# A change to a kernel

A Trainium2 kernel in raw Bass. Each change is traced through the code before it is run; then its result is given, and at the end why.

## The inputs

The reference program's inputs, by name, type and shape:

~~~text
x: float32 [32, 128, 128]
ctx_1024: float32 [32, 128, 128]
L0_xattn_Wq: float32 [128, 128]
L0_xattn_Wk: float32 [128, 128]
L0_xattn_Wv: float32 [128, 128]
L0_xattn_Wo: float32 [128, 128]
L0_ffn_norm_weight: float32 [128]
L0_ffn_router_w: float32 [8, 128]
L0_ffn_sw1: float32 [128, 512]
L0_ffn_sb1: float32 [512]
L0_ffn_sw2: float32 [512, 128]
L0_ffn_sb2: float32 [128]
L0_ffn_ew1: float32 [8, 128, 512]
L0_ffn_eb1: float32 [8, 512]
L0_ffn_ew2: float32 [8, 512, 128]
L0_ffn_eb2: float32 [8, 128]
L1_xattn_w_q: float32 [128, 128]
L1_xattn_w_k: float32 [128, 128]
L1_xattn_w_v: float32 [128, 128]
L1_xattn_w_o: float32 [128, 128]
L1_ffn_Wg: float32 [8, 128]
L1_ffn_ln_scale: float32 [8, 128]
L1_ffn_ln_bias: float32 [8, 128]
L1_ffn_W1: float32 [8, 128, 32]
L1_ffn_b1: float32 [8, 32]
L1_ffn_W2: float32 [8, 32, 128]
L1_ffn_b2: float32 [8, 128]
~~~

## The kernel

This version passes the check below. Parts that the changes do not touch are left out, as marked.

~~~python
from contextlib import ExitStack
import numpy as np
import concourse.bass as bass
from concourse import mybir
P = 128
B = 32
H, D = 16, 8
BLK = 8
GB = 4
G = B // GB
GT = GB * P
E0, HID = 8, 512
NE = E0 + 1
# ... lines 14 to 20 stand in the diff
EARLY_STATS = 22
V_COLS = 2 * (D + 1)
V_HALF = BLK * V_COLS + D + 1
Q_TERMS = (0, 0, 0, 1, 1, 2)
K_TERMS = (0, 1, 2, 0, 1, 0)
TILE = P // 2
SCORE_ROWS = TILE - 2
STACKS = 2 * len(Q_TERMS)
MAX_ROWS = 2 * 2 * BLK
CHUNK = 4
HALF = B // 2
HBLK = (2 * HALF * P + E0 * (P - 1)) // P
HCHUNK = -(-HBLK // CHUNK)
HSLOT = HCHUNK * CHUNK
NBLK, NCHUNK, NSLOT = 2 * HBLK, 2 * HCHUNK, 2 * HSLOT
CHUNKS_IN = 3
CHUNKS_OUT = 2
SCALE = float(1.0 / np.sqrt(np.float32(D)))
EPS_LN, EPS_RMS, EPS_TOP = 1e-5, 1e-8, 1e-6
ALU = mybir.AluOpType
ACT = mybir.ActivationFunctionType
F32 = mybir.dt.float32
BF16 = mybir.dt.bfloat16
F32R = mybir.dt.float32r
U32 = mybir.dt.uint32
AX = mybir.AxisListType.X
def wait(eng, sem, value):
    if not (isinstance(value, int) and value <= 0):
        eng.wait_ge(sem, value)
def slot_of(k):
    return k // HBLK * HSLOT + k % HBLK
def chunk_blocks(c):
    first = c // HCHUNK * HBLK
    return first + CHUNK * (c % HCHUNK), first + min(CHUNK * (c % HCHUNK + 1), HBLK)
class Stage:
    pass
class Kernel:
    def __init__(self, nc, ins, out):
        self.nc, self.ins, self.out = nc, ins, out
        self.ctx = ExitStack()
        self.open_sems = []
    def sb(self, name, shape, dtype=F32):
        return self.ctx.enter_context(self.nc.sbuf_tensor(name, shape, dtype))
    def sem(self, name):
        self.open_sems.append(self.nc.alloc_semaphore(name=name))
        return self.open_sems[-1]
    def renew_semaphores(self):
        self.nc.clear_and_free_semaphores(self.open_sems)
        self.open_sems = []
        self.nc.all_engine_barrier()
    def sems(self, prefix, names):
        return {n: self.sem(f"{prefix}_{n}") for n in names.split()}
    def build(self):
        nc = self.nc
        with self.ctx:
            self.x = self.sb("x", [P, B, P])
            sc = self.sb("scratch", [P, 8 * GT])[:]
            self.c_in = sc[:, 0:2 * GT].rearrange("p (r n) -> p r n", r=2)
            self.cT = sc[:, 2 * GT:4 * GT].rearrange("p (r n) -> p r n", r=2)
            self.xT = sc[:, 4 * GT:6 * GT].rearrange("p (r n) -> p r n", r=2)
            self.xn = sc[:, 6 * GT:7 * GT]
            self.hat = sc[:, 7 * GT:8 * GT]
            self.x_norm = sc.rearrange("p (b t) -> p b t", b=B)
            self.temp = self.sb("temp", [P, 8, GT])
# ... lines 85 to 88 left out
            self.q_stack = self.sb("q_stack", [P, SLOTS, BLK * GT], BF16)
            self.k_stack = self.sb("k_stack", [P, SLOTS, BLK * GT], BF16)
            self.one_rows = self.sb("one_rows", [P, 2], BF16)
            self.nmT = self.sb("nmT", [MAX_ROWS, 2, P], BF16)
# ... lines 93 to 95 left out
            self.xs = nc.dram_tensor("xs", (NSLOT * P, P), F32)
# ... lines 97 to 113 left out
    def consts(self):
# ... lines 115 to 118 left out
        with nc.Block() as block:
            @block.gpsimd
            def _(pool):
# ... lines 122 to 129 left out
                nc.gpsimd.tensor_tensor(pair[:], self.ident[:, SCORE_ROWS:TILE], self.ident[:, TILE + SCORE_ROWS:P],
# ... lines 131 to 162 left out
    def attention(self, l):
        nc, ps = self.nc, self.psum
        rope = l == 0
        s = self.sems(f"a{l}", """w_in stats mv veps rstd xn xn_tr c_tr xT cT mm_q mm_k v_mm
            t1_q t2_q rot_q t1_k t2_k rot_k high_q high_k rest_q rest_k mid_q mid_k low_q low_k v_out
            zeroed p1 negmax nm_zero split_high split nm_tr nm_out
            p2 exps v_zero v_st pv u_out u_tr den y y_tr yT o_mm x_add routed0 routed""")
        x_in = [self.sem(f"a{l}_x_in{g}") for g in range(G)]
        c_in = [self.sem(f"a{l}_c_in{r}") for r in range(2)]
        stacked = [self.sem(f"a{l}_stacked{r}") for r in range(SLOTS)]
        gathered = [self.sem(f"a{l}_gathered{r}") for r in range(YG)]
        nm_sent = [self.sem(f"a{l}_nm_sent{r}") for r in range(2)]
        cleared = [self.sem(f"a{l}_cleared{r}") for r in range(SLOTS)] if l == 0 else None
        C_AT, V_AT, K_AT, Q_AT, X_AT = (-4, -1, -2, 0, -2) if rope else (-4, -1, -2, 4, 2)
        STAT_AT, NORM_AT = (-9, -4) if rope else (-6, -1)
        HIGH_AT = 3 if rope else 1
        MID_AT = 4 if rope else 2
        LATE = 22 if rope else 26
        GATHER = 20
        FIRST = -17
        with ExitStack() as local:
            def sb(name, shape, dtype=F32):
                return local.enter_context(nc.sbuf_tensor(f"a{l}_{name}", shape, dtype))
            v_all = sb("v", [P, B, P])
            parts = [sb(f"{n}_parts", [P, 2, 3, GT], BF16) for n in "qk"]
            q_stack, k_stack, nmT = self.q_stack, self.k_stack, self.nmT
# ... lines 189 to 192 left out
            negmax = sb("negmax", [P, 2, 2, BLK])
# ... lines 194 to 196 left out
            v_par = v_st[:].rearrange("p r (n x) -> p r n x", n=2)[:, :, :, 0:BLK * V_COLS]
            v_heads = v_par.rearrange("p r n (m c) -> p r n m c", c=V_COLS)
            u = sb("u", [P, 2, P])
            rden = sb("rden", [P, BLK, 2])
            y = sb("y", [P, P])
            yT = sb("yT", [P, P])
            yg = sb("yg", [P, YG, 2, P]) if l == 1 else None
            t2 = [sb(f"t2_{n}", [P, GT]) for n in "qk"] if rope else None
            rot = [sb(f"rot_{n}", [P, GT]) for n in "qk"] if rope else None
            rest = [sb(f"rest_{n}", [P, GT]) for n in "qk"]
            if l == 1:
                self.ffn1_buffers(sb)
            w_q, w_qs, w_k, w_ks, w_v, w_o = (self.attn_w[:, n] for n in range(6))
            weights = ((w_q, w_qs), (w_k, w_ks))
            cos4 = self.rope_t[:, 0:1].to_broadcast([P, GB, P])
            sin4 = self.rope_t[:, 1:2].to_broadcast([P, GB, P])
            pt = self.temp[:].rearrange("p (r h a) (b t) -> p r h a b t", r=2, h=2, b=4)
            P1_BANK, P2_BANK, A_BANK, B_BANK, PV_BANK, TAIL_BANK = 0, 2, 4, 5, 6, 7
            nm_psum = ps[:, PV_BANK].bitcast(BF16)[:, 4 * P:5 * P]
            sums = ps[:, TAIL_BANK, 0:2 * P].rearrange("p (m c) -> p m c", c=32)[:, :, 0:V_COLS].rearrange(
                "p m (n d) -> p m n d", n=2)
            y_heads = y[:].rearrange("p (n m d) -> p m n d", n=2, m=BLK)
            zero_word = self.zero[:].to_broadcast([P, BLK * GT // 2])
            one_word = self.one_rows[:].bitcast(F32).to_broadcast([P, BLK * GT // 2])
            qk = "qk"
            def four(ap):
                return ap.rearrange("p (b t) -> p b t", b=GB)
            def at(t, offset, first=0):
                g, j = (t - offset) // GB + 2, (t - offset) % GB
                return g if j == first and 0 <= g < G else None
            def p1_bank(b, unit):
                return A_BANK if b >= LATE and unit == 1 else P1_BANK
            def ring(g):
                return g % SLOTS, g // SLOTS + 1
            with nc.Block() as block:
                @block.sync
                def _(sp):
                    def load_c(g):
                        wait(sp, s["c_tr"], g - 1)
                        sp.dma_start(four(self.c_in[:, g % 2]), self.ins["ctx"][:, bass.ts(g, GB)],
                                     ).then_inc(c_in[g % 2], 16)
                    if l == 0:
                        sp.dma_start(self.x[:, 0:GB], self.ins["x"][:, 0:GB]).then_inc(x_in[0], 16)
                    load_c(0)
                    sp.dma_start(self.attn_w[:], self.ins[f"attn_w{l}"]).then_inc(s["w_in"], 16)
                    if rope:
                        sp.dma_start(self.rope_t[:], self.ins["rope"]).then_inc(s["w_in"], 16)
                    load_c(1)
                    if l == 1:
                        self.ffn1_load(sp)
                    if l == 0:
                        for g in range(1, G):
                            sp.dma_start(self.x[:, bass.ts(g, GB)], self.ins["x"][:, bass.ts(g, GB)],
                                         ).then_inc(x_in[g], 16)
                    def stack(g, w, part):
                        slot = g % SLOTS
                        sp.wait_ge(s[("high_", "mid_", "low_")[part] + qk[w]], g + 1)
                        if part == 0 and w == 1:
                            if l == 0:
                                sp.wait_ge(cleared[slot], 2)
                            wait(sp, s["p2"], 2 * GB * (g - SLOTS + 1))
                        for t in range(len(Q_TERMS)):
                            if (Q_TERMS, K_TERMS)[w][t] != part:
# ... lines 260 to 271 stand in the diff
                def _(pool):
                    nc.gpsimd.memset(nm_cols[:], 0.0).then_inc(s["nm_zero"], 1)
                    nc.gpsimd.memset(v_st[:], 0.0).then_inc(s["v_zero"], 1)
                    pool.wait_ge(s["v_zero"], 1)
                    pool.wait_ge(s["nm_zero"], 1)
                    for r in range(2):
                        nc.gpsimd.memset(v_heads[:, r, :, :, D:D + 1], 1.0).then_inc(s["v_st"], 1)
                    def gather(b):
                        wait(pool, s["routed"], b - HALF - YG + 1)
                        for n in range(2):
                            pool.indirect_dma_start(yg[:, b % YG, n], None, self.ys[:],
                                                    bass.IndirectOffsetOnAxis(self.slots[:, b, n:n + 1], 0),
                                                    ).then_inc(gathered[b % YG], 16)
                    def inverse_std(g):
                        pool.wait_ge(s["mv"], GB * (g + 1))
                        nc.gpsimd.tensor_scalar(veps[:, g % 2], mv[:, g % 2, :, 1], EPS_LN, None, ALU.add).then_inc(s["veps"], 1)
                        pool.wait_ge(s["veps"], g + 1)
                        wait(pool, s["xn"], 2 * (g - 1))
                        nc.gpsimd.tensor_tensor(rstd[:, g % 2], veps[:, g % 2], self.half[:, 0:GB], ALU.pow).then_inc(s["rstd"], 1)
                    def rotate(w, g):
                        n = qk[w]
                        pool.wait_ge(s["t1_" + n], g + 1)
                        pool.wait_ge(s["t2_" + n], g + 1)
                        nc.gpsimd.tensor_tensor(rot[w][:], rot[w][:], t2[w][:], ALU.add).then_inc(s["rot_" + n], 1)
                    def remainder(w, g):
                        n = qk[w]
                        pool.wait_ge(s["high_" + n], g + 1)
                        wait(pool, s["low_" + n], g)
                        nc.gpsimd.tensor_tensor(rest[w][:], rot[w][:], parts[w][:, g % 2, 0], ALU.subtract,
                                                ).then_inc(s["rest_" + n], 1)
                    def low(w, g):
                        n = qk[w]
                        pool.wait_ge(s["mid_" + n], g + 1)
                        nc.gpsimd.tensor_tensor(parts[w][:, g % 2, 2], rest[w][:], parts[w][:, g % 2, 1], ALU.subtract,
                                                ).then_inc(s["low_" + n], 1)
                    def values(b):
                        pool.wait_ge(s["v_out"], b // GB + 1)
                        if b == 0:
                            pool.wait_ge(s["v_st"], 2)
                        wait(pool, s["pv"], 2 * (b - 1))
                        nc.gpsimd.tensor_copy(v_heads[:, b % 2, :, :, 0:D],
                                              v_all[:, b].rearrange("p (n m d) -> p n m d", n=2, d=D),
                                              ).then_inc(s["v_st"], 1)
                    def split(b):
                        r = b % 2
                        pool.wait_ge(s["negmax"], 2 * b + 2)
                        wait(pool, s["nm_tr"], b - 1)
                        nc.gpsimd.tensor_copy(nm_parts[:, r, :, 0], negmax[:, r]).then_inc(s["split_high"], 1)
                        pool.wait_ge(s["split_high"], b + 1)
# ... lines 321 to 327 stand in the diff
                        if 0 <= t - 2 < B:
                            values(t - 2)
                        for w, offset in ((1, K_AT), (0, Q_AT)):
                            g = at(t, offset + 2)
                            if rope and g is not None:
                                rotate(w, g)
                            g = at(t, offset + HIGH_AT)
                            if rope and g is not None:
                                remainder(w, g)
                            g = at(t, offset + MID_AT)
                            if g is not None:
                                low(w, g)
                        g = at(t, STAT_AT + 3)
                        if g is not None:
                            inverse_std(g)
                        if l == 1 and HALF <= t + GATHER < B:
                            gather(t + GATHER)
                        if l == 1 and t == 0:
                            self.ffn1_weights_pool(pool)
                    if l == 0:
                        self.inverse_scales(pool, 0)
                        self.inverse_scales(pool, 1)
                    if l == 1:
                        self.ffn1_pool(pool)
                @block.scalar
                def _(act):
                    def copy_c(g):
                        act.wait_ge(s["c_tr"], g + 1)
                        wait(act, s["v_mm"], g - 1)
                        wait(act, s["mm_k"], (2 if rope else 1) * (g - 1))
                        nc.scalar.activation(self.cT[:, g % 2], ps[:, B_BANK], ACT.Copy).then_inc(s["cT"], 1)
                    def copy_x(g):
                        act.wait_ge(s["xn_tr"], g + 1)
                        wait(act, s["mm_q"], (2 if rope else 1) * (g - 1))
                        nc.scalar.activation(self.xT[:, g % 2], ps[:, B_BANK], ACT.Copy).then_inc(s["xT"], 1)
                    def copy_v(g):
                        act.wait_ge(s["v_mm"], g + 1)
                        nc.scalar.activation(v_all[:, bass.ts(g, GB)], four(ps[:, B_BANK]), ACT.Copy).then_inc(s["v_out"], 1)
                    def high(w, g):
                        n = qk[w]
                        act.wait_ge(s[("rot_" if rope else "mm_") + n], g + 1)
                        if g >= 2:
                            slot, turns = ring(g - 2)
                            act.wait_ge(stacked[slot], 16 * STACKS * turns)
                        nc.scalar.activation(parts[w][:, g % 2, 0], rot[w][:] if rope else ps[:, A_BANK],
                                             ACT.Copy).then_inc(s["high_" + n], 1)
                    def middle(w, g):
                        n = qk[w]
                        act.wait_ge(s["rest_" + n], g + 1)
                        nc.scalar.activation(parts[w][:, g % 2, 1], rest[w][:], ACT.Copy).then_inc(s["mid_" + n], 1)
                    def exp(b, half):
                        act.wait_ge(s["p2"], 2 * b + half + 1)
                        wait(act, s["pv"], 2 * (b - 2) + half + 1)
                        nc.scalar.activation(pt[:, b % 2, half].rearrange("p a b t -> p a (b t)"),
                                             ps[:, P2_BANK:P2_BANK + 2], ACT.Exp, scale=SCALE).then_inc(s["exps"], 1)
                    def copy_u(b):
                        act.wait_ge(s["pv"], 2 * b + 2)
                        wait(act, s["u_tr"], b)
                        nc.scalar.activation(u[:].rearrange("p a t -> p (a t)"), ps[:, PV_BANK, 0:2 * P], ACT.Copy,
                                             ).then_inc(s["u_out"], 1)
                    def copy_nm(b):
                        r = b % 2
# ... lines 390 to 403 stand in the diff
                        nc.scalar.activation(yT[:], ps[:, TAIL_BANK, 0:P], ACT.Copy).then_inc(s["yT"], 1)
                    if l == 0:
# ... lines 406 to 412 stand in the diff
                        if 0 <= t - 1 < B:
                            copy_nm(t - 1)
                        for w, offset in ((1, K_AT), (0, Q_AT)):
                            g = at(t, offset + HIGH_AT)
                            if g is not None:
                                high(w, g)
                            g = at(t, offset + MID_AT)
                            if g is not None:
                                middle(w, g)
                        for piece, offset in ((copy_c, C_AT), (copy_v, V_AT), (copy_x, X_AT)):
# ... lines 423 to 430 stand in the diff
                            copy_u(t - 3)
                        if 0 <= t - 4 < B:
                            copy_yT(t - 4)
                        n = NSLOT * GB // B
                        if l == 0 and t >= 0 and t % GB == 1 and t < B:
                            rows = self.xs[:].rearrange("(c p) d -> p c d", p=P)
                            act.dma_start(rows[:, bass.ts(t // GB, n)], self.zeros[:].unsqueeze(1).to_broadcast([P, n, P]),
                                          ).then_inc(self.cleared_rows, 16)
                        if l == 1 and t == 4:
                            self.ffn1_weights_act(act)
                    if l == 1:
                        self.ffn1_act(act, B_BANK, A_BANK, P1_BANK, PV_BANK)
                @block.vector
                def _(dve):
                    def routed(b):
                        dve.wait_ge(gathered[b % YG], 32 * ((b - HALF) // YG + 1))
                        nc.vector.scalar_tensor_tensor(self.x[:, b], yg[:, b % YG, 0], self.gates[:, b, 0:1],
                                                       self.x[:, b], ALU.mult, ALU.add).then_inc(s["routed0"], 1)
                    def routed_second(b):
                        dve.wait_ge(s["routed0"], b - HALF + 1)
                        nc.vector.scalar_tensor_tensor(self.x[:, b], yg[:, b % YG, 1], self.gates[:, b, 1:2],
                                                       self.x[:, b], ALU.mult, ALU.add).then_inc(s["routed"], 1)
                    def statistics(g, j):
                        b = GB * g + j
                        if l == 0:
                            dve.wait_ge(x_in[g], 16)
                        elif b >= HALF:
                            routed(b)
                            routed_second(b)
                            dve.wait_ge(s["routed"], b - HALF + 1)
                        nc.vector.bn_stats(bn[:, g % 2, j], self.x[:, b]).then_inc(s["stats"], 1)
                        dve.wait_ge(s["stats"], b + 1)
                        wait(dve, s["rstd"], g - 1)
                        wait(dve, s["xn"], 2 * (g - 1))
                        nc.vector.bn_aggr(mv[:, g % 2, j], bn[:, g % 2, j]).then_inc(s["mv"], 1)
                    def norm(g, half):
                        dve.wait_ge(s["mv"], GB * (g + 1))
                        dve.wait_ge(s["rstd"], g + 1)
                        wait(dve, s["xn_tr"], g)
                        for j in (2 * half, 2 * half + 1):
                            last = nc.vector.tensor_scalar(self.xn[:, j * P:(j + 1) * P], self.x[:, GB * g + j],
                                                           mv[:, g % 2, j, 0:1], rstd[:, g % 2, j:j + 1], ALU.subtract, ALU.mult)
                        last.then_inc(s["xn"], 1)
                    def rotate(w, g):
                        n = qk[w]
                        dve.wait_ge(s["mm_" + n], 2 * g + 1)
                        wait(dve, s["high_" + n], g)
                        wait(dve, s["rest_" + n], g)
                        nc.vector.tensor_tensor(four(rot[w][:]), four(ps[:, A_BANK]), cos4, ALU.mult,
                                                ).then_inc(s["t1_" + n], 1)
                    def rotate_swapped(w, g):
                        n = qk[w]
                        dve.wait_ge(s["mm_" + n], 2 * g + 2)
                        wait(dve, s["rot_" + n], g)
                        nc.vector.tensor_tensor(four(t2[w][:]), four(ps[:, A_BANK]), sin4, ALU.mult,
                                                ).then_inc(s["t2_" + n], 1)
                    def remainder(w, g):
                        n = qk[w]
                        dve.wait_ge(s["high_" + n], g + 1)
                        wait(dve, s["low_" + n], g)
                        nc.vector.tensor_tensor(rest[w][:], ps[:, A_BANK], parts[w][:, g % 2, 0], ALU.subtract,
# ... lines 492 to 504 left out
                    def normalise(b):
# ... lines 506 to 509 left out
                        nc.vector.tensor_tensor(y_heads, sums[:, :, :, 0:D], rden[:].unsqueeze(3).to_broadcast([P, BLK, 2, D]),
                                                ALU.mult).then_inc(s["y"], 1)
                    nc.vector.memset(ps[:, PV_BANK], 0.0).then_inc(s["zeroed"], 1)
                    if l == 0:
                        for slot in (0, 2):
                            nc.vector.tensor_copy(k_stack[:, slot].bitcast(F32), one_word).then_inc(cleared[slot], 1)
# ... lines 516 to 519 left out
                    for t in range(FIRST, B + 4):
# ... lines 521 to 524 left out
                        for j in range(GB):
                            g = at(t, STAT_AT + j)
                            if g is not None:
                                statistics(g, j)
                        for half in range(2):
                            g = at(t, NORM_AT + half)
                            if g is not None:
# ... lines 532 to 534 left out
                        for w, offset in ((1, K_AT), (0, Q_AT)):
                            g = at(t, offset)
                            if rope and g is not None:
                                rotate(w, g)
                            g = at(t, offset + 1)
                            if g is not None:
# ... lines 541 to 560 left out
                def _(pe):
                    def a_free(t):
                        for w, offset in ((1, K_AT), (0, Q_AT)):
                            g = at(t, offset)
                            if g is not None:
                                pe.wait_ge(s[("t1_" if rope else "rest_") + qk[w]], g + 1)
                            g = at(t, offset + 1)
                            if rope and g is not None:
                                pe.wait_ge(s["t2_" + qk[w]], g + 1)
                    def b_free(t):
                        for done, offset in (("cT", C_AT), ("v_out", V_AT), ("xT", X_AT)):
                            g = at(t, offset)
                            if g is not None:
# ... lines 574 to 590 left out
                    def cols(stack, b, blk, par, rows):
                        c0 = blk * GT + b % GB * P
                        return stack[TILE * par:TILE * par + rows, b // GB % SLOTS, c0:c0 + P]
                    def p1(b, unit):
# ... lines 595 to 603 left out
                        for j in range(4):
                            for par in range(2):
                                blk = 4 * unit + j
                                last = nc.tensor.matmul(ps[:, bank + par, bass.ts(j, P)],
                                                        cols(q_stack, b, blk, par, SCORE_ROWS),
                                                        cols(k_stack, b, blk, par, SCORE_ROWS),
                                                        start=True, stop=True, tile_position=(TILE * par, 0))
                        last.then_inc(s["p1"], 1)
                    def p2(b, half):
                        pe.wait_ge(nm_sent[b % 2], 32 * (b // 2 + 1))
                        wait(pe, s["exps"], 2 * b + half)
                        for j in range(4):
                            for par in range(2):
                                blk = 4 * half + j
                                last = nc.tensor.matmul(ps[:, P2_BANK + par, bass.ts(j, P)],
                                                        cols(k_stack, b, blk, par, TILE),
                                                        cols(q_stack, b, blk, par, TILE),
                                                        start=True, stop=True, tile_position=(TILE * par, 0))
                        last.then_inc(s["p2"], 1)
                    def pv(b, half):
                        if half == 0:
                            pe.wait_ge(s["v_st"], b + 3)
                            wait(pe, s["u_out"], b)
                            pe.wait_ge(s["nm_out"], min(b + 3, B))
# ... lines 628 to 635 left out
                    def transpose_nm(b):
                        pe.wait_ge(s["split"], b + 1)
                        wait(pe, s["u_out"], b - 2)
                        wait(pe, s["nm_out"], b)
# ... lines 640 to 655 left out
                    for t in range(FIRST, B + 4):
# ... lines 657 to 664 left out
                        if 0 <= t - 3 < B:
                            p2(t - 3, 1)
                        if 0 <= t < B:
                            if t % GB == 0:
                                slot, turns = ring(t // GB)
                                pe.wait_ge(stacked[slot], 16 * STACKS * turns)
# ... lines 671 to 675 left out
                        for w, offset in ((1, K_AT), (0, Q_AT)):
                            for swapped in range(2 if rope else 1):
                                g = at(t, offset + swapped)
                                if g is not None:
# ... lines 680 to 686 left out
                        if 0 <= t - 2 < B:
                            p2(t - 2, 0)
# ... lines 689 to 693 left out
                        for piece, offset in ((transpose_c, C_AT), (product_v, V_AT), (transpose_x, X_AT)):
                            g = at(t, offset)
                            if g is not None:
                                for back in range(1, GB):
                                    b_free(t - back)
                                piece(g)
                        if 0 <= t - 4 < B:
                            output(t - 4)
                    if l == 1:
                        self.ffn1_pe(pe, s, B_BANK, A_BANK, P1_BANK, P2_BANK, PV_BANK, TAIL_BANK)
    def ffn0(self):
        nc, ps = self.nc, self.psum
        s = self.sems("f0", """small_in b2_src bias_in sel tri iota b_hi b_rest b_mid b_low rows_zero
            b2_in sw_in w_in xn xn_tr xT logit_mm prob
            top eq rank best m0 left m1 mask total rtot prefix scan small pos slot block_of
            up h down acc bx_tr bxT bw bup bh0 bh1 bdown by add0 add1""")
        gathered = [self.sem(f"f0_gathered{g}") for g in range(G // 2)]
        chunk_in = [self.sem(f"f0_chunk_in{r}") for r in range(CHUNKS_IN)]
        stored = [self.sem(f"f0_stored{r}") for r in range(CHUNKS_OUT)]
        UP_BANK, PFX_BANK, XT_BANK = 0, 7, 6
        OUT_BANKS = (4, 5)
        XT_BANKS = (6, 5, 4) + (XT_BANK,) * (G - 3)
        U_BANKS, X_BANKS, Y_BANKS = ((0, 1), (2, 3)), (6, 4), (5, 7)
        LOGIT_COL = 2 * E0 * HALF
        SH = E0
        xn = self.x_norm
        with ExitStack() as local:
            def sb(name, shape, dtype=F32):
                return local.enter_context(nc.sbuf_tensor(f"f0_{name}", shape, dtype))
            rw = sb("rw", [P, E0])
            nw = sb("nw", [P, 1])
            b2_src = sb("b2_src", [1, P])
            b_rest = sb("b_rest", [1, P])
            b_parts = sb("b_parts", [1, 3, P], BF16)
            b2_shared = sb("b2_shared", [P, P], BF16)
            b2_all = sb("b2_all", [P, E0, P])
            sel3 = sb("sel3", [P, P], BF16)
            tri = sb("tri", [P, P], BF16)
            ones16 = sb("ones16", [P, P], BF16)
            mv, scale = self.fmv, self.fscale
            iota_i = sb("iota_i", [P, E0], mybir.dt.int32)
            rev = sb("rev", [P, E0])
            starts_i = sb("starts_i", [1, HSLOT], mybir.dt.int32)
            starts = sb("starts", [1, HSLOT])
            prob = sb("prob", [P, B, E0])
            spare = self.attn_w[:].rearrange("p n d -> p (n d)")
            left = spare[:, 0:E0 * HALF].rearrange("p (b e) -> p b e", e=E0)
            eq = spare[:, E0 * HALF:2 * E0 * HALF].rearrange("p (b e) -> p b e", e=E0)
            m0 = sb("m0", [P, B, E0])
            m1 = sb("m1", [P, B, E0])
            mask = sb("mask", [P, 2, E0, HALF], BF16)
            top = sb("top", [P, 2, B])
            best = sb("best", [P, 2, B])
            total = sb("total", [P, B])
            rtot = sb("rtot", [P, B])
            run = spare[:, 2 * E0 * HALF:3 * E0 * HALF]
            pos = self.temp[:, 3, 0:E0 * HALF]
            small = sb("small", [P, 10, E0])
            slotf = sb("slotf", [P, B, 2])
            after = sb("after", [1, HSLOT, E0 - 1], BF16)
            blockf = sb("blockf", [1, HSLOT])
            block_of = sb("block_of", [1, NSLOT], U32)
            w1 = sb("w1", [P, NE, HID + HB])
            w2 = sb("w2", [P, NE, HID])
            xT = sb("xT", [P, G, GT])
# ... lines 759 to 765 stand in the diff
            yg = xT[:].rearrange("p (n g) (j d) -> p n (g j) d", n=2, d=P)
            tiles = [slice(HALF * i, HALF * (i + 1)) for i in range(2)]
            with nc.Block() as block:
                @block.sync
                def _(sp):
                    for dst, name in ((rw[:], "f0_rw"), (nw[:], "f0_nw")):
                        sp.dma_start(dst, self.ins[name]).then_inc(s["small_in"], 16)
                    sp.dma_start(b2_src[:], self.ins["f0_b2"][SH:NE]).then_inc(s["b2_src"], 16)
                    sp.dma_start(w1[:, SH, 0:HID], self.ins["f0_w1"][:, SH]).then_inc(s["sw_in"], 16)
                    sp.dma_start(w2[:, SH], self.ins["f0_w2"][:, SH]).then_inc(s["sw_in"], 16)
                    sp.dma_start(w1[:, :, HID:HID + HB], self.ins["f0_b1"].rearrange("p (e h) -> p e h", e=NE),
                                 ).then_inc(s["bias_in"], 16)
                    sp.wait_ge(s["b_low"], 1)
                    sp.wait_ge(s["rows_zero"], 1)
                    for part in range(3):
                        sp.dma_start(b2_shared[part:part + 1], b_parts[:, part]).then_inc(s["b2_in"], 16)
                    for e in range(E0):
                        sp.dma_start(w1[:, e, 0:HID], self.ins["f0_w1"][:, e]).then_inc(s["w_in"], 16)
                        sp.dma_start(w2[:, e], self.ins["f0_w2"][:, e]).then_inc(s["w_in"], 16)
                    sp.dma_start(b2_all[:], self.ins["f0_b2"][0:E0].unsqueeze(0).to_broadcast([P, E0, P]),
                                 ).then_inc(s["w_in"], 16)
                    def load(c):
                        first, end = chunk_blocks(c)
                        r = c % CHUNKS_IN * CHUNK
                        sp.dma_start(chunks[:, r:r + end - first], xs_rows[:, first:end]).then_inc(chunk_in[c % CHUNKS_IN], 16)
                    for c in range(NCHUNK):
                        if c % HCHUNK == 0:
                            sp.wait_ge(self.scattered[c // HCHUNK], 16 * 2 * HALF)
                        if c == 0:
                            for first in range(CHUNKS_IN):
                                load(first)
                        if c + CHUNKS_IN < NCHUNK:
                            if (c + CHUNKS_IN) // HCHUNK == 1:
                                sp.wait_ge(self.scattered[1], 16 * 2 * HALF)
                            sp.wait_ge(s["bx_tr"], chunk_blocks(c)[1])
                            load(c + CHUNKS_IN)
                        first, end = chunk_blocks(c)
                        r = c % CHUNKS_OUT * CHUNK
                        sp.wait_ge(s["by"], end)
                        sp.dma_start(ys_rows[:, first:end], y_out[:, r:r + end - first]).then_inc(stored[c % CHUNKS_OUT], 16)
                    for r in range(CHUNKS_OUT):
                        sp.wait_ge(stored[r], 16 * len(range(r, NCHUNK, CHUNKS_OUT)))
                @block.gpsimd
                def _(pool):
                    def scatter(b):
                        p = b // HALF
                        pool.wait_ge(s["slot"], p + 1)
                        for n in range(2):
                            pool.indirect_dma_start(
                                self.xs[:], bass.IndirectOffsetOnAxis(self.slots[:, b, n:n + 1], 0), xn[:, b], None,
                            ).then_inc(self.scattered[p], 16)
                    self.inverse_scales(pool, 2)
                    nc.gpsimd.memset(b2_shared[:], 0.0).then_inc(s["rows_zero"], 1)
                    nc.gpsimd.memset(tri[:], 1.0).then_inc(s["tri"], 1)
                    nc.gpsimd.memset(ones16[:], 1.0).then_inc(s["tri"], 1)
                    nc.gpsimd.memset(sel3[:], 1.0).then_inc(s["sel"], 1)
                    nc.gpsimd.iota(iota_i[:], pattern=[[1, E0]], base=0, channel_multiplier=0).then_inc(s["iota"], 1)
                    nc.gpsimd.iota(starts_i[:], pattern=[[P, HSLOT]], base=0, channel_multiplier=0,
                                   ).then_inc(s["iota"], 1)
                    pool.wait_ge(s["sel"], 1)
# ... lines 826 to 842 left out
                    for r in range(CHUNKS_OUT):
                        pool.wait_ge(stored[r], 16 * len(range(r, HCHUNK, CHUNKS_OUT)))
# ... lines 845 to 850 left out
                def _(act):
                    def copy_xT(g):
                        act.wait_ge(s["xn_tr"], g + 1)
                        nc.scalar.activation(xT[:, g], ps[:, XT_BANKS[g]], ACT.Copy, scale=nw[:, 0:1]
# ... lines 855 to 887 left out
                    for k in range(NBLK + 1):
                        if k < NBLK:
                            act.wait_ge(s["bx_tr"], k + 1)
                            wait(act, s["bup"], 2 * (k - 1))
                            nc.scalar.activation(bxT[:, k % 2], ps[:, X_BANKS[k % 2], 0:P], ACT.Copy,
# ... lines 893 to 903 left out
                def _(dve):
# ... lines 905 to 962 left out
                    def places(p):
# ... lines 964 to 1007 left out
                        nc.vector.tensor_copy(self.slots[:, tiles[p]], slotf[:, tiles[p]]).then_inc(s["slot"], 1)
# ... lines 1009 to 1051 left out
                    def block_weights(k):
                        slot = slot_of(k)
# ... lines 1054 to 1057 left out
                        e = dve.value_load(block_of[0:1, slot:slot + 1], min_val=0, max_val=E0 - 1)
# ... lines 1059 to 1075 left out
                    for k in range(NBLK + 4):
# ... lines 1077 to 1085 left out
                        if 0 <= k - 2 < NBLK:
                            n = k - 2
                            c = slot_of(n) // CHUNK
                            dve.wait_ge(s["bdown"], n + 1)
                            wait(dve, stored[c % CHUNKS_OUT], 16 * (c // CHUNKS_OUT))
                            nc.vector.tensor_tensor(y_out[:, slot_of(n) % (CHUNK * CHUNKS_OUT)], ps[:, Y_BANKS[n % 2], 0:P],
                                                    b2_all[:, expert.pop(n)], ALU.add).then_inc(s["by"], 1)
                @block.tensor
                def _(pe):
# ... lines 1095 to 1101 left out
                    def logits(g):
                        pe.wait_ge(s["xT"], g + 1)
                        if g == G // 2:
                            pe.wait_ge(s["prob"], 1)
                            pe.wait_ge(s["slot"], 1)
# ... lines 1107 to 1173 left out
                    def block_transpose(k):
                        slot = slot_of(k)
# ... lines 1176 to 1180 left out
                        if slot % CHUNK == 0:
                            c = slot // CHUNK
                            pe.wait_ge(chunk_in[c % CHUNKS_IN], 16 * (c // CHUNKS_IN + 1))
                        wait(pe, s["bxT"], k - 1)
                        nc.tensor.transpose(ps[:, X_BANKS[k % 2], 0:P], chunks[:, slot % (CHUNK * CHUNKS_IN)], self.ident[:],
                                            ).then_inc(s["bx_tr"], 1)
                    def block_up(k):
                        slot = slot_of(k)
                        if k == HBLK:
                            pe.wait_ge(s["block_of"], 6)
                        experts[k] = pe.value_load(block_of[0:1, slot:slot + 1], min_val=0, max_val=E0 - 1)
# ... lines 1192 to 1200 left out
                    def block_down(k):
# ... lines 1202 to 1205 left out
                        if k == 1:
                            pe.wait_ge(s["slot"], 2)
# ... lines 1208 to 1256 left out
    def ffn1_load(self, sp):
# ... lines 1258 to 1260 left out
        for dst, name in pairs:
            sp.dma_start(dst[:], self.ins[name]).then_inc(f.s["w_in"], 16)
    def ffn1_store(self, sp):
        f = self.f1
        for g in range(G):
            sp.wait_ge(f.s["out"], g + 1)
            sp.dma_start(self.out[:, bass.ts(g, GB)], self.x[:, bass.ts(g, GB)]).then_inc(f.out_dma[g % 2], 16)
        for r in range(2):
            sp.wait_ge(f.out_dma[r], 16 * G // 2)
# ... lines 1270 to 1300 left out
    def ffn1_weights_act(self, act):
# ... lines 1302 to 1304 left out
        for part in range(3):
            act.dma_start(f.b2_rows[E1 * (part + 1):E1 * (part + 2)], f.b2_parts[:, part]).then_inc(f.s["b2_rows"], 16)
# ... lines 1307 to 1316 left out
    def ffn1_act(self, act, XT_BANK, GATE_BANK, UP_BANK, DOWN_BANK):
        nc, ps, f = self.nc, self.psum, self.f1
        def copy_xT(g):
            act.wait_ge(f.s["xh_tr"], g + 1)
            wait(act, f.s["up"], NB1 * (g - 1))
            nc.scalar.activation(f.xT[:, g % 2], ps[:, XT_BANK], ACT.Copy).then_inc(f.s["xT"], 1)
        def copy_out(g):
            act.wait_ge(f.s["down"], g + 1)
            wait(act, f.s["back"], g)
            nc.scalar.activation(f.outT[:], ps[:, DOWN_BANK], ACT.Copy).then_inc(f.s["outT"], 1)
        def copy_mask(g):
            act.wait_ge(f.s["mask_tr"], g + 1)
            wait(act, f.s["down"], g)
            nc.scalar.activation(f.maskT[:], ps[0:4 * E1, GATE_BANK].bitcast(BF16)[:, GT:2 * GT], ACT.Copy,
# ... lines 1331 to 1412 left out
    def ffn1_pe(self, pe, a, XT_BANK, GATE_BANK, UP_BANK, SPREAD_BANK, DOWN_BANK, BACK_BANK):
# ... lines 1414 to 1453 left out
        def down(g):
            if g == 0:
                pe.wait_ge(f.s["b2_rows"], 16 * 3)
                pe.wait_ge(a["u_out"], B)
                pe.wait_ge(a["nm_out"], B)
# ... lines 1459 to 1488 left out
def rope_tables():
# ... lines 1490 to 1494 left out
    return np.stack([cos.T[order // 2], sin.T[order // 2] * sign[:, None]], axis=1).astype(np.float32)
def channel_order():
    return np.arange(P).reshape(2, BLK, D).transpose(0, 2, 1).reshape(-1)
def kernel(**inputs):
# ... lines 1499 to 1507 left out
    for l, (q, k, v, o) in enumerate((("L0_xattn_Wq", "L0_xattn_Wk", "L0_xattn_Wv", "L0_xattn_Wo"),
                                      ("L1_xattn_w_q", "L1_xattn_w_k", "L1_xattn_w_v", "L1_xattn_w_o"))):
        arrays[f"attn_w{l}"] = np.ascontiguousarray(np.stack(
# ... lines 1511 to 1537 left out
~~~

## The check

Each version is built for the chip and then run in the instruction-level simulator with its race detector on. The run must end, and the outputs must be finite and agree with the reference within bounds. A version can fail by a data race, a semaphore race, a deadlock, NaN or inf, wrong values, a read of memory that it has not written, or a refusal by the build. The simulator fills memory that was never written with NaN and refuses most reads of bytes that still belong to an earlier tile. The race detector takes semaphore waits and drains, with what follows from them, as order. Queue order serves between TensorE's matmuls and transposes, except in the row-tile case below; on another engine it does not order a compute instruction's write after an earlier compute instruction's read, whatever the distance. It also counts as data races, when nothing orders them, two engines on one PSUM bank and 32-partition quadrant, reads included; two matmuls from different row tiles of one tiling mode into one bank and quadrant; and two Pool instructions in which different Q7 cores both read or both write the same 16 partitions, the cores being counted from each operand's start partition. A wait on an engine's compute instruction covers its earlier compute instructions. Most reads of SBUF or PSUM bytes last written under another tensor's name are refused, padding included.

## Change 1, to the kernel above

~~~diff
--- before.py
+++ after.py
@@ -14,7 +14,7 @@
 HB = HID // P
 E1, H1 = 8, 32
 NB1 = E1 * H1 // P
-SLOTS = 3
+SLOTS = 4
 YG = 8
 WARM = 10
 SCALES_AT = (0, 16, 28, 32)
@@ -260,12 +260,28 @@
                                 continue
                             sp.dma_start((q_stack, k_stack)[w][t:P:BLK, slot], parts[w][:, g % 2, part],
                                          ).then_inc(stacked[slot], 16)
-                    for g in range(G):
-                        if g + 2 < G:
+                    def send_nm(b):
+                        r = b % 2
+                        sp.wait_ge(s["nm_out"], b + 1)
+                        wait(sp, s["p2"], 2 * (b - SLOTS * GB) + 2)
+                        for n in range(2):
+                            rows = q_stack[SCORE_ROWS + n:P:TILE, b // GB % SLOTS].rearrange(
+                                "p (b j t) -> p b j t", b=BLK, j=GB)[:, :, b % GB]
+                            sp.dma_start(rows, nmT[2 * BLK * n:2 * BLK * (n + 1), r]).then_inc(nm_sent[r], 16)
+                    for t in range(FIRST, B + 2):
+                        if 0 <= t - 1 < B:
+                            send_nm(t - 1)
+                        g = at(t, C_AT + 1)
+                        if g is not None and g + 2 < G:
                             load_c(g + 2)
-                        for w in (1, 0):
-                            for part in range(3):
-                                stack(g, w, part)
+                        for w, offset in ((1, K_AT), (0, Q_AT)):
+                            g = at(t, offset + HIGH_AT)
+                            if g is not None:
+                                stack(g, w, 0)
+                            g = at(t, offset + MID_AT)
+                            if g is not None:
+                                stack(g, w, 1)
+                                stack(g, w, 2)
                     if l == 1:
                         self.ffn1_store(sp)
                 @block.gpsimd
@@ -321,7 +337,8 @@
                         nc.gpsimd.tensor_tensor(nm_parts[:, r, :, 1], negmax[:, r], nm_parts[:, r, :, 0],
                                                 ALU.subtract).then_inc(s["split"], 1)
                     if l == 0:
-                        nc.gpsimd.memset(q_stack[:, 2].bitcast(F32), 0.0).then_inc(cleared[2], 1)
+                        for slot in range(2, SLOTS):
+                            nc.gpsimd.memset(q_stack[:, slot].bitcast(F32), 0.0).then_inc(cleared[slot], 1)
                     for t in range(FIRST, B + 2):
                         if 0 <= t - 1 < B:
                             split(t - 1)
@@ -390,14 +407,6 @@
                         act.wait_ge(s["nm_tr"], b + 1)
                         wait(act, nm_sent[r], 32 * (b // 2))
                         nc.scalar.activation(nmT[:, r], nm_psum[0:MAX_ROWS], ACT.Copy).then_inc(s["nm_out"], 1)
-                    def send_nm(b):
-                        r = b % 2
-                        act.wait_ge(s["nm_out"], b + 1)
-                        wait(act, s["p2"], 2 * (b - SLOTS * GB) + 2)
-                        for n in range(2):
-                            rows = q_stack[SCORE_ROWS + n:P:TILE, b // GB % SLOTS].rearrange(
-                                "p (b j t) -> p b j t", b=BLK, j=GB)[:, :, b % GB]
-                            act.dma_start(rows, nmT[2 * BLK * n:2 * BLK * (n + 1), r]).then_inc(nm_sent[r], 16)
                     def copy_yT(b):
                         act.wait_ge(s["y_tr"], b + 1)
                         wait(act, s["o_mm"], b)
@@ -406,7 +415,8 @@
                         for slot in range(2):
                             nc.scalar.activation(q_stack[:, slot].bitcast(F32), zero_word, ACT.Copy,
                                                  ).then_inc(cleared[slot], 1)
-                        nc.scalar.activation(k_stack[:, 1].bitcast(F32), one_word, ACT.Copy).then_inc(cleared[1], 1)
+                        for slot in (1, 3):
+                            nc.scalar.activation(k_stack[:, slot].bitcast(F32), one_word, ACT.Copy).then_inc(cleared[slot], 1)
                     for t in range(FIRST, B + 4):
                         if 0 <= t - 3 < B:
                             exp(t - 3, 1)
@@ -423,8 +433,6 @@
                             g = at(t, offset + 1)
                             if g is not None:
                                 piece(g)
-                        if 0 <= t - 1 < B:
-                            send_nm(t - 1)
                         if 0 <= t - 2 < B:
                             exp(t - 2, 0)
                         if 0 <= t - 3 < B:
@@ -759,7 +767,7 @@
             h = sb("h", [P, 2, HB, GT])
             bxT = sb("bxT", [P, 2, P])
             bw = sb("bw", [P, 2, HID + HB])
-            y_out = sb("y_out", [P, CHUNKS_OUT * CHUNK, P])
+            y_out = self.temp[:, 4:6].rearrange("p a (k d) -> p (a k) d", d=P)
             chunks = xn[:, 0:CHUNKS_IN * CHUNK]
             xs_rows = self.xs[:].rearrange("(c p) d -> p c d", p=P)
             ys_rows = self.ys[:].rearrange("(c p) d -> p c d", p=P)
~~~

### Trace

1. The diff in order.
- `SLOTS` 3→4: two stacks, the `stacked` and `cleared` lists, every modulus by `SLOTS`, and the reuse waits.
- sync: `send_nm` arrives from scalar, and the straight loop over g becomes a loop over t; it touches q_stack rows 62, 63, 126, 127, `nm_sent`, `nm_out`, `p2`, `c_in` and `stacked`.
- gpsimd: q_stack slots 2 and 3 are cleared.
- scalar: `send_nm` and its call go; k_stack slots 1 and 3 are filled from `one_word`.
- ffn0: `y_out` becomes a view of `temp[:, 4:6]`.

2. Space in ffn0, bytes per partition. A slot takes 8\*512\*2 = 8192, so two stacks of four take 65536. x, scratch and temp: 49152. Running sum 114688. w1 9\*516\*4 = 18576 and w2 18432: 151696. xT and h, 16384 each: 184464. bxT 1024, bw 4128, b2_all 4096: 193712. prob, m0, m1 3072 and mask 512: 197296. attn_w 3072, rope_t 1024, ident 512, nmT 512: 202416. Small printed tiles: b2_src, b_rest 1024; b_parts 768; b2_shared, sel3, tri, ones16 1024; small 320; top, best 512; total, rtot 256; slotf 256; starts pair 320 (HSLOT = 40); after 560; blockf 160; block_of 320; rw, nw, iota, rev about 100: 5620, giving 208036. The persistent slots, gates and zeros add about 1024 if shaped as their uses suggest: about 209060. The Trainium skill's SBUF page gives about 208 KiB usable, 212992. About 3.9 KB remains for fmv, fscale, half, zero and similar small tiles declared in lines left out. With the old 4096-byte y_out the sum would be about 213150, so the view is what makes room. The exact total cannot be formed, but no large named tile is missing.

3. Space in attention 1: 114688 + v 16384 + parts 12288 + yg 8192 + rest 4096 = 155648, then u, y, yT at 2048 and small tiles. The ffn1 buffers are unseen; with 256 hidden columns, some 50 KiB is free for them. Attention 0 has t2 and rot at 8192 in place of yg. Neither looks like the peak.

4. Are the new slots initialised exactly once per part? Slot 0: scalar q, vector k. Slot 1: scalar q, scalar k. Slot 2: Pool q, vector k (`for slot in (0, 2)`). Slot 3: Pool q, scalar k. Each `cleared` semaphore reaches 2, matching `sp.wait_ge(cleared[slot], 2)`. The new k write is a ScalarE activation to SBUF with the same view as slot 1. Could layer 1 read slot 3 unwritten? `stack` writes partitions t::8 for t = 0..5; the rest of the rows below 62 stay as layer 0 set them, and layer 0 uses slot 3 at g = 3 and 7.

5. Reuse of a slot. At g = 4 the wait is `p2` ≥ 8\*(4-4+1) = 8, both halves of batches 0 to 3. At g = 7 it is 32, batches 0 to 15, including group 3 (12 to 15). The PE issues p1(b) before p2(b), and a wait on the later instruction covers the earlier. K comes first in both layers, so the wait under `w == 1`, part 0 precedes the q stacks. `send_nm(16)` waits 2\*(16-16)+2 = 2: p2 of batch 0 complete. For b = 31 the value is 32, batch 15. Stacks never touch rows 62, 63, 126 or 127, whose residues mod 8 are 6 and 7.

6. The `stacked` counts. `ring(5)` gives slot 1, turns 2: 16\*12\*2 = 384. Can increments of g = 4 satisfy the wait for 192 on g = 0? They sit behind `p2` ≥ 8, after the PE has passed its wait at t = 0. Scalar's `high(w, 2)` also waits for 192 on slot 0, and `high(w, 4)` comes later on that queue, so stack(4) cannot start before. No mixed increments.

7. `send_nm` on sync. The DMA reads nmT after `sp.wait_ge(s["nm_out"], b + 1)`, which the activation itself raises. Overwriting: `copy_nm(b)` waits `nm_sent[r]` ≥ 32\*(b//2); at b = 2 that is 32, both DMAs of b = 0. Hence send_nm(2), which needs nm_out ≥ 3, cannot overlap send_nm(0) on one semaphore. `p2(b, half)` waits 32\*(b//2+1), the full count. Is the DMA ordered after the clear of q_stack? Sync itself waited on `cleared` before the slot's first stack. The waits removed from scalar were for `nm_out` and `p2`; its remaining work carries its own: `exp` waits p2, `copy_u` waits pv.

8. Does sync's new order make a cycle? With at(), group g falls at t = 4g-8+offset. Layer 0: k high 4g-7, k mid 4g-6, q high 4g-5, q mid 4g-4. The PE needs group g at t = 4g. The stack at 4g-7 wants p2 through batch 4g-13, whose second half is PE tick 4g-10; its nm was sent at sync tick 4g-12. Scalar's high k at 4g-7 wants all stacks of g-2, issued by sync by 4g-12. Both point backwards.

9. Layer 1: k high 4g-9, k mid 4g-8, q high 4g-3, q mid 4g-2. The p2 needed at sync 4g-9 is PE tick 4g-10. Scalar's high k at 4g-9 wants the q low stack of g-2 at sync tick 4g-10. That tick starts with send_nm(4g-11), fed by `copy_nm(4g-11)`, scalar tick 4g-10, one tick before that `high`. For it the PE's transpose_nm needs split at Pool tick 4g-10, nm_out and an older u_out. The tick of transpose_nm's call is in lines left out, but scalar's copy_nm precedes its other work both before and after the change. Example g = 2: sync tick -1 waits p2 ≥ 8\*(-1), skipped. g = 7: sync tick 19 sends nm 18, then waits p2 ≥ 32; batch 15's second half is PE tick 18.

10. Same-tick mutual waits on sync. At tick t it blocks in send_nm(t-1) before issuing stacks. Those stacks are needed by the PE no earlier than two ticks later (4g-2 against 4g), and copy_nm(t-1) precedes `high` and `middle` in scalar's tick. Pool does `split(t-1)` before `low`. Nothing feeding nm_out(t-1) comes after this tick's stacks.

11. load_c: t = 4g-11, loading g+2 after c_tr ≥ g+1; transpose_c(g) is at 4g-12, and c of g+2 is used at 4g-4. g = 0..5 gives t = -11..9, inside range(-17, 34). Batch 31 is sent at t = 32, also inside. The last q stack is at 24 or 26. Every DMA is issued.

12. y_out: [P, 2, 512] to [P, 8, 128], matching CHUNKS_OUT\*CHUNK = 8, and (a k) is contiguous. Written fp32 by VectorE, read by DMA under the same tensor `temp`. `pos` uses temp[:, 3] only, so disjoint. Attention 0's pt covers rows 4 and 5, but its readers end before the next Block; ffn0 ends with waits on both `stored`, before attention 1's exps. Reuse within: block n waits stored 16\*(c//2) of its chunk's parity, as before. Any other temp use in ffn0 would be in lines 905 to 1007 and neighbours, left out.

13. Weighing. The printed lines give consistent counts, backward-pointing waits and full initialisation. The riskiest new access is send_nm's DMA into q_stack from sync, closed by `wait(sp, s["p2"], 2 * (b - SLOTS * GB) + 2)` together with the `nm_out` wait. What remains open is the tight ffn0 space and an unseen use of temp rows 4 and 5. The forecast is a pass.

Verdict before the run: it passes the check (chance of passing: 82 in 100).

### Result

The version passed the check. It also gave the right result on a Trainium2 chip.

## Why change 1 passed

A near version deadlocked:

~~~text
DeadlockException: Deadlock detected!
simulate(): machine quiescent with 8 timeline(s) still parked — deadlock:
  Core 0: SP waits for PE, PE waits for SP.
  Core 0: SP is stuck at I-13594 (DMACopy, kernel.py:261): a1_p2 (Sem140) is 6 and must be >= 8. PE I-16606 (Matmult, kernel.py:624) would add 1, but comes 8 instructions after I-16598, where PE is stuck; 57 more instructions would add to it.
  Core 0: PE is stuck at I-16598 (EventSemaphore, just before kernel.py:624): a1_nm_sent1 (Sem177) is 32 and must be >= 64. SP I-13598 (DMACopy, kernel.py:270) would add 16, but comes 3 instructions after I-13594, where SP is stuck; 29 more instructions would add to it.
[cut]
~~~

From that version to this one:

~~~diff
--- before.py
+++ after.py
@@ -15,5 +15,5 @@
 E1, H1 = 8, 32
 NB1 = E1 * H1 // P
-SLOTS = 3
+SLOTS = 4
 YG = 8
 WARM = 10
@@ -338,5 +338,6 @@
                                                 ALU.subtract).then_inc(s["split"], 1)
                     if l == 0:
-                        nc.gpsimd.memset(q_stack[:, 2].bitcast(F32), 0.0).then_inc(cleared[2], 1)
+                        for slot in range(2, SLOTS):
+                            nc.gpsimd.memset(q_stack[:, slot].bitcast(F32), 0.0).then_inc(cleared[slot], 1)
                     for t in range(FIRST, B + 2):
                         if 0 <= t - 1 < B:
@@ -415,5 +416,6 @@
                             nc.scalar.activation(q_stack[:, slot].bitcast(F32), zero_word, ACT.Copy,
                                                  ).then_inc(cleared[slot], 1)
-                        nc.scalar.activation(k_stack[:, 1].bitcast(F32), one_word, ACT.Copy).then_inc(cleared[1], 1)
+                        for slot in (1, 3):
+                            nc.scalar.activation(k_stack[:, slot].bitcast(F32), one_word, ACT.Copy).then_inc(cleared[slot], 1)
                     for t in range(FIRST, B + 4):
                         if 0 <= t - 3 < B:
@@ -766,5 +768,5 @@
             bxT = sb("bxT", [P, 2, P])
             bw = sb("bw", [P, 2, HID + HB])
-            y_out = sb("y_out", [P, CHUNKS_OUT * CHUNK, P])
+            y_out = self.temp[:, 4:6].rearrange("p a (k d) -> p (a k) d", d=P)
             chunks = xn[:, 0:CHUNKS_IN * CHUNK]
             xs_rows = self.xs[:].rearrange("(c p) d -> p c d", p=P)
~~~

The risk is that sync now both waits for a free slot and sends the rows that `p2` needs. In `stack`, `wait(sp, s["p2"], 2 * GB * (g - SLOTS + 1))` blocks every later send on that queue.

In layer 1 the K high part of group g is stacked at tick 4g-9, and batch b is sent at tick b+1. With `SLOTS = 3` the wait covers batches up to 4g-9, whose rows go out at 4g-8, one tick behind the block. For g = 3, sync at tick 3 wants `p2` ≥ 8, which includes batch 3, sent at tick 4.

The message shows exactly this: `a1_p2` is 6 and must be 8, while PE is stuck on `a1_nm_sent1` at 32 of 64, batch 3's first half. I-13598, which would raise it, stands behind I-13594 on SP.

With `SLOTS = 4` the wait covers only batches to 4g-13, sent at 4g-12. For g = 4, tick 7 needs batch 3, sent at tick 4. In the kernel before the change, scalar sent these rows, so SP's wait did not hold them back.

The fourth slot needs its own clear and one fills, which the Pool and scalar loops give; the `y_out` view saves 4096 bytes in `ffn0`. The rule comes from the code and message: one queue's wait blocks its later sends.

The trace in hindsight. The forecast was right. Step 9 decided it: `p2` needed at sync tick 4g-9 comes from PE tick 4g-10. Step 8 did the same for layer 0. Neither tried three slots, where layer 1 fails by one tick. Recounted and correct: 8192 bytes per slot, 384 for `ring(5)`, the 208036 sum.

One clause of step 9 is false: scalar's `copy_nm` does not precede all its other work, since `exp(t - 3, 1)` stands before it in each tick. The conclusion stands, because that `exp` needs `p2` of batch t-3, whose rows sync sends two ticks earlier, at tick t-2. Steps 2 and 3 rested on unprinted tiles, step 9 on the unseen place of `transpose_nm`'s call, step 12 on unseen uses of `temp`. The simulator pass settles these for the simulator: the build fitted and nothing raced or stuck. The separate chip run also gave the right result. That the old `y_out` would overflow is not run; it is likely, from about 213156 bytes against about 212,800.

To carry over. When sends move onto a queue that also waits for buffer reuse, compute for each layer's offsets the tick of that wait and the tick at which the same queue sends what the awaited work needs; the send must come first.
